# A change to a kernel

A Trainium2 kernel in raw Bass. Each change is traced through the code before it is run; then its result is given, and at the end why.

## The inputs

The reference program's inputs, by name, type and shape:

~~~text
x: float32 [4096, 256]
adj: float32 [4096, 4096]
L0_gnn_W: float32 [256, 256]
L0_gnn_b: float32 [256]
L1_gnn_weight: float32 [256, 256]
L2_gnn_weight: float32 [256, 256]
L2_gnn_bias: float32 [256]
~~~

## The kernel

This version passes the check below. Parts that the changes do not touch are left out, as marked.

~~~python
import concourse.bass as bass
from concourse import mybir
from contextlib import ExitStack
P = 128
F32 = mybir.dt.float32
F16 = mybir.dt.float16
BF16 = mybir.dt.bfloat16
I32 = mybir.dt.int32
ALU = mybir.AluOpType
ACT = mybir.ActivationFunctionType
AX = mybir.AxisListType
RMAX = bass.bass_isa.ReduceOp.max
# ... lines 13 to 17 left out
GSC = 2.0 ** 10
VSC = 16.0
# ... lines 20 to 31 left out
def since(eng, sem, count):
    if count > 0:
        eng.wait_ge(sem, count)
def gnn_kernel(nc, x, adj, w0, b0, w1, w2, bias2, out):
    N, D = x.shape
    NB = N // P
    C = D // P
    GB = 4
    NG = NB // GB
    GW = GB * P
    QW = N // 4
    assert D == 256 and N == 4096
# ... lines 44 to 46 left out
    at_dram = nc.dram_tensor("at_dram", (NG, P, NB * GW), BF16, kind="Internal").ap()
    at_t = at_dram.rearrange("g p (t c) -> g p t c", c=GW)
    with ExitStack() as ctx:
        def sb(name, shape, dt):
            return ctx.enter_context(nc.sbuf_tensor(name, shape, dt))
        sem = {n: ctx.enter_context(nc.semaphore(n)) for n in SEMS}
# ... lines 53 to 55 left out
        a1_loaded = [ctx.enter_context(nc.semaphore(f"a1_loaded{i}")) for i in range(7)]
        c1_loaded = [ctx.enter_context(nc.semaphore(f"c1_loaded{i}")) for i in range(3)]
        c2_loaded = [ctx.enter_context(nc.semaphore(f"c2_loaded{i}")) for i in range(3)]
        a3_loaded = [ctx.enter_context(nc.semaphore(f"a3_loaded{i}")) for i in range(8)]
        xs = sb("xs", [P, NB, D], F32)
        val_hi0 = sb("val_hi0", [P, NB, D + 2], F16)
        val_lo0 = sb("val_lo0", [P, NB, D], F16)
# ... lines 63 to 69 left out
        hnt = sb("hnt", [P, 2, C, N], F16)
        y0 = hnt[:, :, :, :].rearrange("p a c n -> p (a c n)").bitcast(F32).rearrange("p (t d) -> p t d", d=D)
        junk = [y0[:, NB - 4 + i, :].bitcast(BF16) for i in range(4)]
        ring = sb("ring", [P, 8 * N], BF16)
        slot = [ring[:, i * N:(i + 1) * N].rearrange("p (t c) -> p t c", c=GW) for i in range(8)]
# ... lines 75 to 81 stand in the diff
        chunk1 = [ring[:, i * 2048:(i + 1) * 2048].rearrange("p (b c) -> p b c", b=GB) for i in range(3)]
        chunk2 = [ring[:, (3 + i) * 2048:(4 + i) * 2048].rearrange("p (b c) -> p b c", b=GB) for i in range(3)]
        temps = ring[:, 3 * N:5 * N]
        p1 = [temps[:, i * 1024:(i + 1) * 1024].bitcast(F32) for i in range(2)]
        p2t = [temps[:, (2 + i) * 1024:(3 + i) * 1024].bitcast(F32) for i in range(2)]
        hi2 = [temps[:, 4096 + i * 512:4608 + i * 512].bitcast(F16) for i in range(2)]
        lo2 = [temps[:, 5120 + i * 512:5632 + i * 512].bitcast(F16) for i in range(2)]
        w_all = sb("w_all", [P, 3 * C * D], F32)
# ... lines 90 to 96 stand in the diff
        hs = sb("hs", [P, 4 * D], F32)
# ... lines 98 to 103 stand in the diff
        ident_b = sb("ident_b", [P, P], BF16)
        small = sb("small", [P, 400], F32)
        taken = [0]
        def col(n):
            taken[0] += n
# ... lines 109 to 114 left out
        s1 = col(NB)
        f3 = col(NB)
        half = col(NB)
# ... lines 118 to 120 left out
        ve = [col(1) for _ in range(2)]
        rstd = [col(1) for _ in range(2)]
        ss = [col(1) for _ in range(2)]
        ssm = [col(1) for _ in range(2)]
        inv = [col(1) for _ in range(2)]
# ... lines 126 to 141 left out
        ps = ctx.enter_context(nc.psum_tensor("ps", [P, 8, 512], F32))
# ... lines 143 to 160 left out
        groups1 = [NG - 2, NG - 1] + list(range(NG - 2))
        tiles1 = [g * GB + b for g in groups1 for b in range(GB)]
        NT1 = NB * (NG - 2)
        START1 = [i * NT1 / (NB - GB) for i in range(NB)]
        first_after = {q: min(i for i in range(NB) if START1[i] >= NB * (q - 1)) for q in range(2, NG)}
        ident_before = {q: min(i for i in range(NB) if START1[i] >= NB * (q - 2) + 8 * (groups1[q] // 2) - 24)
# ... lines 167 to 172 stand in the diff
        NS = len(order)
        mirrored = [j >= (g + 1) * GB for g, j in order]
        n_mirrored = [sum(mirrored[:n]) for n in range(NS + 1)]
        opens = [n for n in range(NS) if order[n][1] == order[n][0] * GB] + [NS]
        def chunk_of(n):
# ... lines 178 to 192 left out
        def load_x(eng, i, quadrants):
            for a in quadrants:
                eng.dma_start(xs[32 * a:32 * a + 32, 8 * i:8 * i + 8, :],
                              x_q[a, :, 8 * i:8 * i + 8, :]).then_inc(x_loaded[i], 16)
        def store_at(eng, g, r):
            eng.dma_start(at_t[g, :, 8 * r:8 * r + 8, :],
                          at[g % 2][:, 8 * r:8 * r + 8, :]).then_inc(at_stored[g % 2], 16)
        def store_out(eng, done, k, n, quadrants):
            for a in quadrants:
                eng.dma_start(out_q[a, :, k:k + n, :], xs[32 * a:32 * a + 32, k:k + n, :]).then_inc(done, 16)
        block = ctx.enter_context(nc.Block())
        @block.sync
        def _(sp):
# ... lines 206 to 228 left out
            sp.dma_start(bias_bc, bias2.partition_broadcast(P)).then_inc(sem["bias_loaded"], 16)
# ... lines 230 to 233 left out
            for k in range(4 * (NG - 2)):
                g, r = k // 4, k % 4
                sp.wait_ge(sem["z_piece"], before[k] if k < 7 else piece_count(2 + (k - 7) // 4, (k - 7) % 4))
                sp.dma_start(slot1[k % 7], at_t[g, :, 8 * r:8 * r + 8, :]).then_inc(a1_loaded[k % 7], 16)
            def load_chunk(c):
                g, t = pairs[c]
                if c >= 3:
                    sp.wait_ge(sem["p1_done"], GB * (c - 2))
                sp.dma_start(chunk1[c % 3], at_t[g, :, t * GB:(t + 1) * GB, :]).then_inc(c1_loaded[c % 3], 16)
            def load_mirror_chunk(c):
                g, t = mirror_pairs[c]
                if c >= 3:
                    sp.wait_ge(sem["p2_done"], GB * (c - 2))
                sp.dma_start(chunk2[c % 3], at_t[t, :, g * GB:(g + 1) * GB, :]).then_inc(c2_loaded[c % 3], 16)
            sp.wait_ge(sem["z_piece"], piece_count(7, 1))
            load_chunk(0)
            load_chunk(1)
            sp.wait_ge(sem["z_piece"], piece_count(7, 2))
            load_chunk(2)
            load_mirror_chunk(0)
# ... lines 254 to 261 stand in the diff
                if done2 < len(mirror_pairs) and pairs[c][0] != pairs[c][1]:
                    load_mirror_chunk(done2)
# ... lines 264 to 272 stand in the diff
            sp.wait_ge(sem["pv2_done"], n_mirrored[NS])
            for k in range(6, 8):
                sp.dma_start(slot3[k], at_t[1, :, 8 * (k - 4):8 * (k - 3), :]).then_inc(a3_loaded[k], 16)
            for k in range(8, 4 * NG):
                g, r = (k - 8) // 4, k % 4
# ... lines 278 to 281 left out
                sp.dma_start(slot3[k % 8], at_t[k // 4, :, 8 * (k % 4):8 * (k % 4) + 8, :]).then_inc(a3_loaded[k % 8], 16)
# ... lines 283 to 290 left out
        def _(pool):
            pool.memset(ident_f[:, :], 0.0).then_inc(sem["ident_zero"], 1)
            pool.memset(ident_b[:, :], 0.0).then_inc(sem["ident_zero"], 1)
            pool.memset(half, -0.5).then_inc(sem["half_set"], 1)
            pool.memset(one, 1.0).then_inc(sem["one_set"], 1)
            pool.memset(deg, 0.0).then_inc(sem["deg_zero"], 1)
            pool.memset(val_hi0[:, :, D:D + 1], 1.0).then_inc(sem["ones_set"], 1)
            pool.wait_ge(sem["ident_zero"], 2)
            pool.affine_select(out=ident_f[:, :], in_=ident_f[:, :], compare_op=ALU.not_equal, fill=1.0,
                               base=0, pattern=[[-1, P]], channel_multiplier=1).then_inc(sem["ident_f"], 1)
# ... lines 301 to 308 left out
            def inverse_root(g):
# ... lines 310 to 313 left out
                nc.gpsimd.tensor_tensor(dinv[:, g * GB:(g + 1) * GB], dinv[:, g * GB:(g + 1) * GB], half[:, 0:GB],
                                        ALU.pow).then_inc(sem["dinv_ready"], 1)
            pool.wait_ge(sem["one_set"], 1)
            pool.wait_ge(sem["deg_zero"], 1)
            for g in range(NG - 1):
                pool.wait_ge(sem["dsum_done"], 3 * (g + 1))
                pool.wait_ge(sem["asum_done"], 20 * (g + 1))
                since(pool, sem["deg_added"], g)
                nc.gpsimd.tensor_tensor(deg, deg, part[g % 2], ALU.add).then_inc(sem["deg_added"], 1)
# ... lines 323 to 325 left out
            for i, (t, n) in enumerate(batches1):
# ... lines 327 to 329 left out
                nc.gpsimd.tensor_tensor(rstd4[i % 2][:, 0:n], ve4[i % 2][:, 0:n], half[:, 0:n],
                                        ALU.pow).then_inc(sem["rstd1_ready"], 1)
            pool.wait_ge(sem["r3_clamped"], 1)
            nc.gpsimd.tensor_tensor(f3, f3, half, ALU.pow).then_inc(sem["r3_ready"], 1)
            def add_identity(q):
                g = groups1[q]
# ... lines 336 to 338 left out
                else:
                    k = 4 * (q - 2) + g // 2
                    pool.wait_ge(a1_loaded[k % 7], 16 * (k // 7 + 1))
                for b in range(GB):
                    t = g * GB + b
                    a = at[q][:, t, :] if q < 2 else slot1[k % 7][:, t % 8, :]
                    nc.gpsimd.tensor_tensor(a[:, b * P:(b + 1) * P], a[:, b * P:(b + 1) * P], ident_b[:, :],
                                            ALU.add).then_inc(sem["ident_added"], 1)
            add_identity(0)
# ... lines 348 to 363 stand in the diff
        @block.vector
        def _(dve):
            dve.wait_ge(sem["w_loaded"], 48)
            for l in range(3):
                nc.vector.tensor_reduce(wpart[:, l:l + 1], w[:, l, :, :], AX.XY, ALU.max,
                                        apply_absolute_value=True).then_inc(sem["wmax_part"], 1)
            dve.wait_ge(sem["b_loaded"], 16)
            nc.vector.tensor_reduce(wpart[:, 3:4], bias_bc, AX.X, ALU.max,
                                    apply_absolute_value=True).then_inc(sem["wmax_part"], 1)
            def stats0(t):
# ... lines 374 to 376 left out
                since(dve, sem["aggr0_done"], t - 1)
                nc.vector.bn_stats(bn[t % 2], xs[:, t, :]).then_inc(sem["bn0_done"], 1)
                dve.wait_ge(sem["bn0_done"], t + 1)
                nc.vector.bn_aggr(mv4[i % 2][:, b, :], bn[t % 2]).then_inc(sem["aggr0_done"], 1)
                if b == GB - 1:
                    dve.wait_ge(sem["aggr0_done"], t + 1)
                    nc.vector.tensor_scalar(ve4[i % 2], mv4[i % 2][:, :, 1], 1.0, LN_EPS,
                                            ALU.mult, ALU.add).then_inc(sem["var0_ready"], 1)
            def shift0(i):
                dve.wait_ge(sem["rstd0_ready"], i + 1)
                since(dve, sem["h0_done"], (i - 1) * GB)
                nc.vector.scalar_tensor_tensor(nm4[i % 2], mv4[i % 2][:, :, 0], -1.0, rstd4[i % 2],
                                               ALU.mult, ALU.mult).then_inc(sem["nm0_ready"], 1)
# ... lines 390 to 404 left out
            nc.vector.tensor_scalar(thr, p2i[:, 2:3], NORM_EPS * VSC, None, ALU.mult).then_inc(sem["thr_step"], 1)
# ... lines 406 to 448 left out
            nc.vector.tensor_tensor(thr, thr, thr, ALU.mult).then_inc(sem["thr_step"], 1)
# ... lines 450 to 500 left out
            def scales1(i):
# ... lines 502 to 506 left out
                nc.vector.scalar_tensor_tensor(rd4[i % 2][:, 0:n], rstd4[i % 2][:, 0:n], GSC, dinv[:, t0:t0 + n],
                                               ALU.mult, ALU.mult).then_inc(sem["rd1_ready"], 1)
                dve.wait_ge(sem["rd1_ready"], i + 1)
                nc.vector.scalar_tensor_tensor(nm4[i % 2][:, 0:n], mv4[i % 2][:, 0:n, 0], -1.0, rd4[i % 2][:, 0:n],
                                               ALU.mult, ALU.mult).then_inc(sem["nm1_ready"], 1)
            def low1(i):
                t0, n = batches1[i]
                for t in range(t0, t0 + n):
                    dve.wait_ge(sem["hi1_ready"], t + 1)
                    nc.vector.tensor_tensor(g_lo[:, t, :], h1[t % 4], g_hi[:, t, :], ALU.subtract).then_inc(sem["g_ready"], 1)
# ... lines 517 to 528 left out
            nc.vector.tensor_scalar(s1, dinv, p2[:, 1:2], 1.0 / VSC, ALU.mult, ALU.mult).then_inc(sem["s1_ready"], 1)
            dve.wait_ge(sem["r3_ready"], 1)
            nc.vector.tensor_scalar(f3, f3, 1.0, None, ALU.add).then_inc(sem["f3_a"], 1)
            dve.wait_ge(sem["f3_a"], 1)
            nc.vector.tensor_tensor(tmp, row, f3, ALU.mult).then_inc(sem["f3_b"], 1)
# ... lines 534 to 536 left out
            nc.vector.scalar_tensor_tensor(f3, f3, 1.0 / VSC, tmp, ALU.mult, ALU.mult).then_inc(sem["f3_ready"], 1)
            def z_low(q):
                for c in range(C):
                    dve.wait_ge(sem["zhi_done"], C * q + c + 1)
                    nc.vector.scalar_tensor_tensor(z_lo[q % 2][c], ps[:, 2 * (q % 2) + c, :], 1.0 / GSC, z_hi[q % 2][c],
                                                   ALU.mult, ALU.subtract).then_inc(sem["zlo_done"], 1)
# ... lines 543 to 558 stand in the diff
                nc.vector.bn_stats(bn[u], xs[:, k, :]).then_inc(sem["bn2_done"], 1)
                dve.wait_ge(sem["bn2_done"], i + 1)
# ... lines 561 to 581 stand in the diff
                    dve.wait_ge(c1_loaded[c % 3], 16 * (c // 3 + 1))
                if n >= 2:
                    dve.wait_ge(sem["lo1_done"], n - 1)
                dve.wait_ge(sem["exp_done"], n + 1)
                nc.vector.scalar_tensor_tensor(p1[n % 2], chunk1[c % 3][:, r, :], ATTN_EPS, e_t[n % 3],
                                               ALU.add, ALU.mult).then_inc(sem["p1_done"], 1)
            def weights_low(n):
                dve.wait_ge(sem["hi1_done"], n + 1)
                nc.vector.scalar_tensor_tensor(lo1[n % 2], p1[n % 2], PSC, hi1[n % 2],
                                               ALU.mult, ALU.subtract).then_inc(sem["lo1_done"], 1)
            def mirror_weights(n):
                m, c, r = n_mirrored[n], mirror_chunk_of(n), order[n][1] % GB
# ... lines 594 to 597 left out
                dve.wait_ge(sem["t_done"], m + 1)
                nc.vector.scalar_tensor_tensor(p2t[m % 2].rearrange("p (b i) -> p b i", i=P),
                                               chunk2[c % 3][:, :, r * P:(r + 1) * P], ATTN_EPS,
                                               ps[:, 6, :].rearrange("p (b i) -> p b i", i=P),
                                               ALU.add, ALU.mult).then_inc(sem["p2_done"], 1)
            def mirror_low(n):
                m = n_mirrored[n]
                dve.wait_ge(sem["hi2_done"], m + 1)
                nc.vector.scalar_tensor_tensor(lo2[m % 2], p2t[m % 2], PSC, hi2[m % 2],
                                               ALU.mult, ALU.subtract).then_inc(sem["lo2_done"], 1)
            def add_mirror(n):
                (g, j), m = order[n], n_mirrored[n]
                dve.wait_ge(sem["pv2_done"], m + 1)
                if g == 0:
                    nc.vector.tensor_copy(acc[:, j, :], ps[:, 7, 0:D + 1]).then_inc(sem["acc_added"], 1)
                else:
                    dve.wait_ge(sem["acc_added"], m - NB + (g + 1) * GB)
                    nc.vector.tensor_tensor(acc[:, j, :], acc[:, j, :], ps[:, 7, 0:D + 1], ALU.add).then_inc(sem["acc_added"], 1)
# ... lines 616 to 623 left out
            def group_tail(g, i):
                b, u = (i - 1) % GB, g % 2
                k = g * GB + b
                if i == 0:
# ... lines 628 to 631 left out
                    nc.vector.tensor_scalar(rsc, rden, p2[:, 2:3], 1.0 / VSC, ALU.mult, ALU.mult).then_inc(sem["rsc_ready"], 1)
                elif i <= 4:
                    dve.wait_ge(sem["rsc_ready"], g + 1)
                    dve.wait_ge(sem["x_biased"], NB)
                    nc.vector.scalar_tensor_tensor(xs[:, k, :], acc[:, k, 0:D], rsc[:, b:b + 1], xs[:, k, :],
                                                   ALU.mult, ALU.add).then_inc(sem["x3_done"], 1)
                elif i <= 8:
                    dve.wait_ge(sem["x3_done"], k + 1)
                    since(dve, sem["aggr3_done"], k - 1)
                    nc.vector.bn_stats(bn[b % 2], xs[:, k, :]).then_inc(sem["bn3_done"], 1)
                    dve.wait_ge(sem["bn3_done"], k + 1)
                    since(dve, sem["h3_done"], (g - 1) * GB)
                    nc.vector.bn_aggr(mv4[u][:, b, :], bn[b % 2]).then_inc(sem["aggr3_done"], 1)
                elif i == 9:
                    dve.wait_ge(sem["aggr3_done"], (g + 1) * GB)
                    nc.vector.tensor_scalar(ve4[u], mv4[u][:, :, 1], 1.0 / VSC ** 2, LN_EPS / VSC ** 2,
                                            ALU.mult, ALU.add).then_inc(sem["var3_ready"], 1)
                elif i == 10:
                    dve.wait_ge(sem["rstd3_ready"], g + 1)
                    nc.vector.scalar_tensor_tensor(nm4[u], mv4[u][:, :, 0], -1.0, rstd4[u],
                                                   ALU.mult, ALU.mult).then_inc(sem["nm3_ready"], 1)
                else:
# ... lines 654 to 656 left out
                    nc.vector.tensor_tensor(g_lo[:, k, :], xn[b % 2], g_hi[:, k, :],
                                            ALU.subtract).then_inc(sem["lo3_done"], 1)
            weights(0)
            weights_low(0)
            for n in range(NS):
                if n + 1 < NS:
                    weights(n + 1)
                if mirrored[n]:
                    mirror_low(n)
                if n + 1 < NS:
# ... lines 667 to 672 stand in the diff
                for i in tail_at(n):
                    group_tail(order[n][0] - 1, i)
                if n + 1 < NS and mirrored[n + 1]:
                    mirror_weights(n + 1)
            for i in range(tail_at(NS - 1)[-1] + 1, TAIL):
# ... lines 678 to 681 left out
            for k in range(NB):
                dve.wait_ge(sem["acc_done3"], k + 1)
                nc.vector.scalar_tensor_tensor(xs[:, k, :], ps[:, 4 * (1 - k // GB % 2) + k % GB, 0:D], f3[:, k:k + 1],
                                               xs[:, k, :], ALU.mult, ALU.add).then_inc(sem["epi_done3"], 1)
        @block.scalar
        def _(act):
            def column_sum(g, t, width):
# ... lines 689 to 692 left out
                since(act, sem["asum_done"], n - 3)
                nc.scalar.activation(junk[n % 4][:, 0:width], at[g % 2][:, t, 0:width], ACT.Copy,
                                     accum_out=part[g % 2][:, t:t + 1]).then_inc(sem["asum_done"], 1)
            for s in range(STEPS0 + 1):
                if s < NB:
                    i, b = s // GB, s % GB
                    act.wait_ge(sem["nm0_ready"], 2 * (i + 1))
                    since(act, sem["tp0_done"], s - 1)
                    nc.scalar.activation(xn[s % 2], xs[:, s, :], ACT.Relu, bias=nm4[i % 2][:, b:b + 1],
                                         scale=rd4[i % 2][:, b:b + 1]).then_inc(sem["h0_done"], 1)
                if 1 <= s < NB + 1:
                    t = s - 1
                    act.wait_ge(sem["tp0_done"], t + 1)
                    since(act, sem["o0_done"], t - 1)
                    nc.scalar.activation(ht[t % 2], ps[:, 4 + t % 2, 0:D], ACT.Copy).then_inc(sem["ht0_ready"], 1)
                if 2 <= s < NB + 2:
# ... lines 709 to 712 left out
                    nc.scalar.activation(val_hi0[:, t, 0:D], ps[:, 6 + t % 2, 0:D], ACT.Copy,
                                         scale=wsc).then_inc(sem["hi0_done"], 1)
# ... lines 715 to 718 left out
            nc.scalar.activation(w1_hi, w[:, 1, :, :], ACT.Copy).then_inc(sem["w1_high"], 1)
# ... lines 720 to 725 left out
            for i, (t0, n) in enumerate(batches1):
                act.wait_ge(sem["nm1_ready"], i + 1)
                for b in range(n):
                    t = t0 + b
                    since(act, sem["g_ready"], t - 3)
                    nc.scalar.activation(h1[t % 4], xs[:, t, :], ACT.Relu, bias=nm4[i % 2][:, b:b + 1],
                                         scale=rd4[i % 2][:, b:b + 1]).then_inc(sem["h1_done"], 1)
                    act.wait_ge(sem["h1_done"], t + 1)
                    nc.scalar.activation(g_hi[:, t, :], h1[t % 4], ACT.Copy).then_inc(sem["hi1_ready"], 1)
            def z_high(q):
                for c in range(C):
                    act.wait_ge(sem["z_piece"], piece_count(q, 3))
                    if q >= 2:
                        act.wait_ge(sem["o1_done"], GB * (q - 1))
                    nc.scalar.activation(z_hi[q % 2][c], ps[:, 2 * (q % 2) + c, :], ACT.Copy,
                                         scale=1.0 / GSC).then_inc(sem["zhi_done"], 1)
# ... lines 742 to 771 stand in the diff
                    act.wait_ge(sem["p1_done"], n - 2)
                    if mirrored[n - 3]:
                        act.wait_ge(sem["t_done"], n_mirrored[n - 3] + 1)
                nc.scalar.activation(e_t[n % 3], ps[:, 4 + n % 2, :], ACT.Exp, scale=1.0 / VSC ** 2).then_inc(sem["exp_done"], 1)
            def weights_high(n):
                act.wait_ge(sem["p1_done"], n + 1)
                since(act, sem["pv1_done"], n - 1)
                nc.scalar.activation(hi1[n % 2], p1[n % 2], ACT.Copy, scale=PSC).then_inc(sem["hi1_done"], 1)
            def mirror_high(n):
                m = n_mirrored[n]
                act.wait_ge(sem["p2_done"], m + 1)
                since(act, sem["pv2_done"], m - 1)
                nc.scalar.activation(hi2[m % 2], p2t[m % 2], ACT.Copy, scale=PSC).then_inc(sem["hi2_done"], 1)
            def next_values(k):
                g, b = k // GB, k % GB
                act.wait_ge(sem["nm3_ready"], g + 1)
                since(act, sem["lo3_done"], k - 1)
                nc.scalar.activation(xn[k % 2], xs[:, k, :], ACT.Relu, bias=nm4[g % 2][:, b:b + 1],
                                     scale=rstd4[g % 2][:, b:b + 1]).then_inc(sem["h3_done"], 1)
                act.wait_ge(sem["h3_done"], k + 1)
                nc.scalar.activation(g_hi[:, k, :], xn[k % 2], ACT.Copy).then_inc(sem["hi3_done"], 1)
            exps(0)
            weights_high(0)
            exps(1)
# ... lines 796 to 801 stand in the diff
                    if 10 <= i < 14:
                        next_values((order[n][0] - 1) * GB + i - 10)
                if n + 1 < NS and mirrored[n + 1]:
                    mirror_high(n + 1)
            for i in range(max(10, tail_at(NS - 1)[-1] + 1), 14):
# ... lines 807 to 817 left out
        def _(pe):
            pe.wait_ge(sem["ident_f"], 1)
            pe.wait_ge(sem["w_loaded"], 48)
            def block0(k, t):
                lhs = at[k // GB % 2][:, t, (k % GB) * P:(k % GB + 1) * P]
                nc.tensor.matmul(ps[:, k % 8, 0:D + 1], lhs, val_hi0[:, t, 0:D + 1], start=(t == 0), stop=False)
                last = nc.tensor.matmul(ps[:, k % 8, 0:D], lhs, val_lo0[:, t, :], start=False, stop=(t == NB - 1))
                if t == NB - 1:
                    last.then_inc(sem["acc_done0"], 1)
            for s in range(max(NB + 1, len(early))):
                if s < NB:
                    pe.wait_ge(sem["h0_done"], s + 1)
                    since(pe, sem["ht0_ready"], s - 1)
                    for c in range(C):
                        last = nc.tensor.transpose(ps[:, 4 + s % 2, c * P:(c + 1) * P], xn[s % 2][:, c * P:(c + 1) * P], ident_f[:, :])
                    last.then_inc(sem["tp0_done"], 1)
                if 1 <= s < NB + 1:
# ... lines 835 to 837 left out
                    for c in range(C):
                        last = nc.tensor.matmul(ps[:, 6 + t % 2, 0:D], ht[t % 2][:, c * P:(c + 1) * P], w[:, 0, c, :],
                                                start=(c == 0), stop=(c == C - 1))
                    last.then_inc(sem["o0_done"], 1)
# ... lines 842 to 847 left out
            for k in range(GB, NB):
                pe.wait_ge(sem["tr_done"], 4 * k + 4)
                pe.wait_ge(sem["lo0_done"], NB)
                since(pe, sem["y_saved"], k - 7)
                for t in range(NB):
                    block0(k, t)
            def aggregate(q, src, t):
                bank = 2 * (q % 2)
                for c in range(C):
                    nc.tensor.matmul(ps[:, bank + c, :], g_hi[:, t, c * P:(c + 1) * P], src, start=(t == 0), stop=False)
                    last = nc.tensor.matmul(ps[:, bank + c, :], g_lo[:, t, c * P:(c + 1) * P], src,
                                            start=False, stop=(t == NB - 1))
                if t % 8 == 7:
                    last.then_inc(sem["z_piece"], 1)
                return last
            pe.wait_ge(sem["y_saved"], NB - GB)
            for t in range(NB - GB):
                pe.wait_ge(sem["g_ready"], t + 1)
                for q in range(2):
                    if t == groups1[q] * GB:
                        pe.wait_ge(sem["ident_added"], GB * (q + 1))
                    aggregate(q, at[q][:, t, :], t)
            pe.wait_ge(sem["ident_added"], 2 * GB)
            for q in range(2):
# ... lines 872 to 922 stand in the diff
                        transposes_n(i)
                    if T == starts[i] + 3:
# ... lines 925 to 939 stand in the diff
                        last = nc.tensor.matmul(ps[:, 4 + n % 2, :], hnt[:, a, c, j * P:(j + 1) * P],
                                                hnt[:, b, c, g * GW:(g + 1) * GW],
                                                start=(c == 0 and (a, b) == (0, 0)),
                                                stop=(c == C - 1 and (a, b) == (1, 0)))
                last.then_inc(sem["s_done"], 1)
# ... lines 945 to 950 stand in the diff
                    block_sum(b, hi1[n % 2][:, b * P:(b + 1) * P], 0, j, j == g * GB, False)
# ... lines 952 to 961 stand in the diff
            def mirror_weighted(n):
# ... lines 963 to 968 stand in the diff
                                            start=False, stop=(b == GB - 1))
                last.then_inc(sem["pv2_done"], 1)
# ... lines 971 to 976 stand in the diff
                if n + 1 < NS and mirrored[n + 1]:
                    mirror(n + 1)
                if mirrored[n]:
                    mirror_weighted(n)
            def layer3(g, b, t):
                k = 4 * g + t // 8
                last = block_sum(4 * (1 - g % 2) + b, slot3[k % 8][:, t % 8, b * P:(b + 1) * P], 1, t, t == 0, t == NB - 1)
                if t == NB - 1:
                    last.then_inc(sem["acc_done3"], 1)
                return last
            pe.wait_ge(sem["exp_done"], NS)
            pe.wait_ge(sem["p2_done"], n_mirrored[NS])
            pe.wait_ge(sem["acc_added"], n_mirrored[NS])
            for g in range(NG):
# ... lines 991 to 994 left out
                for r in range(4):
                    k = 4 * g + r
                    pe.wait_ge(a3_loaded[k % 8], 16 * (k // 8 + 1))
                    if r < 3:
                        for t in range(8 * r, 8 * r + 8):
                            if g == 0:
                                pe.wait_ge(sem["lo3_done"], t + 1)
                            for b in range(GB):
                                last = layer3(g, b, t)
                        last.then_inc(sem["piece_done3"], 1)
                    else:
                        for b in range(GB):
                            for t in range(8 * r, 8 * r + 8):
                                if g == 0:
                                    pe.wait_ge(sem["lo3_done"], t + 1)
                                last = layer3(g, b, t)
# ... lines 1011 to 1026 left out
~~~

## The check

Each version is built for the chip and then run in the instruction-level simulator with its race detector on. The run must end, and the outputs must be finite and agree with the reference within bounds. A version can fail by a data race, a semaphore race, a deadlock, NaN or inf, wrong values, a read of memory that it has not written, or a refusal by the build. The simulator fills memory that was never written with NaN and refuses most reads of bytes that still belong to an earlier tile.

## Change 1, to the kernel above

~~~diff
--- before.py
+++ after.py
@@ -75,7 +75,7 @@
         at = [ring[:, i * 4 * N:(i + 1) * 4 * N].rearrange("p (t c) -> p t c", c=GW) for i in range(2)]
         order7 = (0, 1, 5, 2, 6, 3, 7)
         slot1 = [slot[i] for i in order7]
-        slot3 = [slot[i] for i in (5, 6, 7, 2, 0, 1, 3, 4)]
+        slot3 = [slot[i] for i in (5, 7, 2, 0, 1, 6, 3, 4)]
         z16 = ring[:, 4 * N:5 * N].bitcast(F16)
         z_hi = [[z16[:, (4 * v + c) * GW:(4 * v + c + 1) * GW] for c in range(C)] for v in range(2)]
         z_lo = [[z16[:, (4 * v + 2 + c) * GW:(4 * v + 3 + c) * GW] for c in range(C)] for v in range(2)]
@@ -90,7 +90,7 @@
         w = w_all[:, :].rearrange("p (l c d) -> p l c d", l=3, c=C)
         w1_hi = w_all[:, 0:256].bitcast(F16).rearrange("p (c d) -> p c d", c=C)
         w1_lo = w_all[:, 256:512].bitcast(F16).rearrange("p (c d) -> p c d", c=C)
-        e_t = [w_all[:, i * 512:(i + 1) * 512] for i in range(3)]
+        e_t = [ring[:, 6 * N + i * 1024:6 * N + (i + 1) * 1024].bitcast(F32) for i in range(3)]
         misc = sb("misc", [P, 3 * D], F32)
         xn = [misc[:, i * D:(i + 1) * D] for i in range(2)]
         bias_bc = misc[:, 2 * D:3 * D]
@@ -98,6 +98,9 @@
         ht = [hs[:, i * D:(i + 1) * D] for i in range(2)]
         s32 = [hs[:, (2 + i) * D:(3 + i) * D] for i in range(2)]
         h1 = [hs[:, i * D:(i + 1) * D] for i in range(4)]
+        late = ring[:, 7 * N:7 * N + 2048].bitcast(F32)
+        ht_late = [late[:, i * D:(i + 1) * D] for i in range(2)]
+        s32_late = [late[:, (2 + i) * D:(3 + i) * D] for i in range(2)]
         hi1 = [hs[:, i * 256:(i + 1) * 256].bitcast(F16) for i in range(2)]
         lo1 = [hs[:, (2 + i) * 256:(3 + i) * 256].bitcast(F16) for i in range(2)]
         ident_f = sb("ident_f", [P, P], F32)
@@ -167,6 +170,28 @@
                         for q in range(3, NG)}
         def piece_count(q, r):
             return 2 * r + q + 1 if q < 2 else 4 * q + r + 1
+        FIRST_LATE = NB - GB
+        late_at = {"project1": {0: 28, 1: 29, 2: 30, 9: 31}, "transposes2": {2: 28, 3: 29, 6: 30, 11: 31},
+                   "project2": {3: 28, 4: 29, 8: 30, 12: 31}, "transposes_n": {0: 27, 5: 28, 7: 29, 10: 30, 14: 31}}
+        def ht_of(i):
+            return ht[i % 2] if i < FIRST_LATE else ht_late[i % 2]
+        late_banks = {}
+        for n in range(NB):
+            bank = 6
+            for kind in ("transposes_n", "transposes2", "project2", "project1"):
+                if n in late_at[kind]:
+                    late_banks[kind, late_at[kind][n]] = bank
+                    bank = 13 - bank
+        def bank_1(i):
+            return late_banks.get(("project1", i), 4)
+        def bank_t(i):
+            return late_banks.get(("transposes2", i), 5)
+        def bank_2(i):
+            return late_banks.get(("project2", i), 6)
+        def bank_n(i):
+            return late_banks.get(("transposes_n", i), 7)
+        def s32_of(i):
+            return s32[i % 2] if i < FIRST_LATE - 1 else s32_late[i % 2]
         pairs = [(g, t) for g in range(NG) for t in range(g, NG)]
         mirror_pairs = [p for p in pairs if p[0] != p[1]]
         order = [(g, j) for g in range(NG) for j in range(g * GB, NB)]
@@ -254,8 +279,7 @@
             load_mirror_chunk(1)
             load_mirror_chunk(2)
             sp.wait_ge(sem["z_piece"], piece_count(7, 3))
-            for k in range(3):
-                sp.dma_start(slot3[k], at_t[0, :, 8 * k:8 * k + 8, :]).then_inc(a3_loaded[k], 16)
+            sp.dma_start(slot3[0], at_t[0, :, 0:8, :]).then_inc(a3_loaded[0], 16)
             done2 = 3
             for c in range(3, len(pairs)):
                 load_chunk(c)
@@ -264,9 +288,14 @@
                     done2 += 1
             for c in range(done2, len(mirror_pairs)):
                 load_mirror_chunk(c)
+            sp.wait_ge(sem["hnt_ready"], NB)
+            sp.dma_start(slot3[1], at_t[0, :, 8:16, :]).then_inc(a3_loaded[1], 16)
             sp.wait_ge(sem["p2_done"], n_mirrored[NS])
+            sp.dma_start(slot3[2], at_t[0, :, 16:24, :]).then_inc(a3_loaded[2], 16)
+            sp.wait_ge(sem["p1_done"], NS - GB)
             sp.dma_start(slot3[3], at_t[0, :, 24:32, :]).then_inc(a3_loaded[3], 16)
             sp.wait_ge(sem["p1_done"], NS)
+            sp.wait_ge(sem["t_done"], n_mirrored[NS])
             for k in range(4, 6):
                 sp.dma_start(slot3[k], at_t[1, :, 8 * (k - 4):8 * (k - 3), :]).then_inc(a3_loaded[k], 16)
             sp.wait_ge(sem["lo1_done"], NS)
@@ -348,16 +377,30 @@
             add_identity(1)
             add_identity(2)
             pool.wait_ge(sem["bias_loaded"], 16)
-            for i, k in enumerate(tiles1):
+            def root_var2(i):
+                pool.wait_ge(sem["var2_ready"], i + 1)
+                nc.gpsimd.tensor_tensor(rstd[i % 2], ve[i % 2], half[:, 0:1], ALU.pow).then_inc(sem["rstd2_ready"], 1)
+            def add_bias(i):
+                k = tiles1[i]
+                pool.wait_ge(sem["xn2_ready"], i + 1)
+                nc.gpsimd.tensor_tensor(xs[:, k, :], xs[:, k, :], bias_bc, ALU.add).then_inc(sem["x_biased"], 1)
+            def root_norm(i):
+                pool.wait_ge(sem["ss_clamped"], i + 1)
+                nc.gpsimd.tensor_tensor(inv[i % 2], ssm[i % 2], half[:, 0:1], ALU.pow).then_inc(sem["inv_ready"], 1)
+            for i in range(FIRST_LATE):
                 for q in range(3, NG):
                     if ident_before[q] == i:
                         add_identity(q)
-                pool.wait_ge(sem["var2_ready"], i + 1)
-                nc.gpsimd.tensor_tensor(rstd[i % 2], ve[i % 2], half[:, 0:1], ALU.pow).then_inc(sem["rstd2_ready"], 1)
-                pool.wait_ge(sem["xn2_ready"], i + 1)
-                nc.gpsimd.tensor_tensor(xs[:, k, :], xs[:, k, :], bias_bc, ALU.add).then_inc(sem["x_biased"], 1)
-                pool.wait_ge(sem["ss_clamped"], i + 1)
-                nc.gpsimd.tensor_tensor(inv[i % 2], ssm[i % 2], half[:, 0:1], ALU.pow).then_inc(sem["inv_ready"], 1)
+                root_var2(i)
+                add_bias(i)
+                root_norm(i)
+            for n in range(max(late_at["transposes_n"]) + 1):
+                if n - 1 in late_at["project1"]:
+                    add_bias(late_at["project1"][n - 1])
+                if n in late_at["project1"]:
+                    root_var2(late_at["project1"][n])
+                if n in late_at["project2"]:
+                    root_norm(late_at["project2"][n])
             for g in range(NG):
                 pool.wait_ge(sem["var3_ready"], g + 1)
                 nc.gpsimd.tensor_tensor(rstd4[g % 2], ve4[g % 2], half[:, 0:GB], ALU.pow).then_inc(sem["rstd3_ready"], 1)
@@ -543,16 +586,10 @@
             def hnt_low(i):
                 k = tiles1[i]
                 dve.wait_ge(sem["hnhi_ready"], i + 1)
-                nc.vector.tensor_tensor(hnt[:, 1, :, k * P:(k + 1) * P], ps[:, 7, 0:D].rearrange("p (c i) -> p c i", c=C),
+                nc.vector.tensor_tensor(hnt[:, 1, :, k * P:(k + 1) * P], ps[:, bank_n(i), 0:D].rearrange("p (c i) -> p c i", c=C),
                                         hnt[:, 0, :, k * P:(k + 1) * P], ALU.subtract).then_inc(sem["hnt_ready"], 1)
-            dve.wait_ge(sem["thr_step"], 2)
-            z_low(0)
-            z_low(1)
-            for i, k in enumerate(tiles1):
-                u = i % 2
-                for q in range(2, NG):
-                    if first_after[q] == i:
-                        z_low(q)
+            def residual2(i):
+                k, u = tiles1[i], i % 2
                 dve.wait_ge(sem["relu1"], i + 1)
                 nc.vector.tensor_tensor(xs[:, k, :], xs[:, k, :], xn[u], ALU.add).then_inc(sem["epi_done1"], 1)
                 dve.wait_ge(sem["epi_done1"], i + 1)
@@ -561,21 +598,37 @@
                 nc.vector.bn_aggr(mv[u], bn[u]).then_inc(sem["aggr2_done"], 1)
                 dve.wait_ge(sem["aggr2_done"], i + 1)
                 nc.vector.tensor_scalar(ve[u], mv[u][:, 1:2], 1.0, LN_EPS, ALU.mult, ALU.add).then_inc(sem["var2_ready"], 1)
-                if i > 0:
-                    hnt_low(i - 1)
+            def normalize2(i):
+                k, u = tiles1[i], i % 2
                 dve.wait_ge(sem["rstd2_ready"], i + 1)
                 nc.vector.tensor_scalar(xn[u], xs[:, k, :], mv[u][:, 0:1], rstd[u],
                                         ALU.subtract, ALU.mult).then_inc(sem["xn2_ready"], 1)
+            def values2(i):
+                k, u = tiles1[i], i % 2
                 dve.wait_ge(sem["s2_ready"], i + 1)
-                nc.vector.tensor_copy(val_hi0[:, k, 0:D], s32[u]).then_inc(sem["hi2_ready"], 1)
+                nc.vector.tensor_copy(val_hi0[:, k, 0:D], s32_of(i)).then_inc(sem["hi2_ready"], 1)
                 dve.wait_ge(sem["sumsq_ready"], i + 1)
                 nc.vector.tensor_tensor(ssm[u], ss[u], thr, ALU.max).then_inc(sem["ss_clamped"], 1)
                 dve.wait_ge(sem["hi2_ready"], i + 1)
-                nc.vector.tensor_tensor(val_lo0[:, k, :], s32[u], val_hi0[:, k, 0:D], ALU.subtract).then_inc(sem["val2_ready"], 1)
+                nc.vector.tensor_tensor(val_lo0[:, k, :], s32_of(i), val_hi0[:, k, 0:D], ALU.subtract).then_inc(sem["val2_ready"], 1)
+            def unit_rows(i):
                 dve.wait_ge(sem["inv_ready"], i + 1)
                 dve.wait_ge(sem["val2_ready"], i + 1)
-                nc.vector.tensor_scalar(s32[u], s32[u], inv[u], VSC, ALU.mult, ALU.mult).then_inc(sem["hn_ready"], 1)
-            hnt_low(NB - 1)
+                nc.vector.tensor_scalar(s32_of(i), s32_of(i), inv[i % 2], VSC, ALU.mult, ALU.mult).then_inc(sem["hn_ready"], 1)
+            dve.wait_ge(sem["thr_step"], 2)
+            z_low(0)
+            z_low(1)
+            for i in range(FIRST_LATE):
+                for q in range(2, NG - 1):
+                    if first_after[q] == i:
+                        z_low(q)
+                residual2(i)
+                if i > 0:
+                    hnt_low(i - 1)
+                normalize2(i)
+                values2(i)
+                unit_rows(i)
+            z_low(NG - 1)
             def weights(n):
                 c, r = chunk_of(n), order[n][1] % GB
                 if r == 0:
@@ -667,6 +720,16 @@
                     weights_low(n + 1)
                 if n > 0 and mirrored[n - 1]:
                     add_mirror(n - 1)
+                if n in late_at["transposes_n"]:
+                    hnt_low(late_at["transposes_n"][n])
+                if n - 1 in late_at["project1"]:
+                    normalize2(late_at["project1"][n - 1])
+                if n - 1 in late_at["project2"]:
+                    unit_rows(late_at["project2"][n - 1])
+                if n in late_at["project2"]:
+                    values2(late_at["project2"][n])
+                if n in late_at["project1"]:
+                    residual2(late_at["project1"][n])
                 if n + 1 in opens:
                     for b in range(GB):
                         group_sum(order[n][0], b)
@@ -742,30 +805,37 @@
             def hnt_high(i):
                 k = tiles1[i]
                 act.wait_ge(sem["tn_done"], i + 1)
-                nc.scalar.activation(hnt[:, 0, :, k * P:(k + 1) * P], ps[:, 7, 0:D].rearrange("p (c i) -> p c i", c=C),
+                nc.scalar.activation(hnt[:, 0, :, k * P:(k + 1) * P], ps[:, bank_n(i), 0:D].rearrange("p (c i) -> p c i", c=C),
                                      ACT.Copy).then_inc(sem["hnhi_ready"], 1)
             act.wait_ge(sem["s1_ready"], 1)
+            def relu_out1(i):
+                act.wait_ge(sem["o1_done"], i + 1)
+                since(act, sem["tp2_done"], i - 1)
+                nc.scalar.activation(xn[i % 2], ps[:, bank_1(i), 0:D], ACT.Relu,
+                                     scale=s1[:, tiles1[i]:tiles1[i] + 1]).then_inc(sem["relu1"], 1)
+            def relu_rows2(i):
+                act.wait_ge(sem["tp2_done"], i + 1)
+                since(act, sem["o2_done"], i - 1)
+                nc.scalar.activation(ht_of(i), ps[:, bank_t(i), 0:D], ACT.Relu).then_inc(sem["ht2_ready"], 1)
+            def copy_out2(i):
+                act.wait_ge(sem["o2_done"], i + 1)
+                since(act, sem["tn_done"], i - 1)
+                nc.scalar.activation(s32_of(i), ps[:, bank_2(i), 0:D], ACT.Copy).then_inc(sem["s2_ready"], 1)
+                act.wait_ge(sem["s2_ready"], i + 1)
+                nc.scalar.activation(ps[:, bank_2(i), 0:D], ps[:, bank_2(i), 0:D], ACT.Square,
+                                     accum_out=ss[i % 2]).then_inc(sem["sumsq_ready"], 1)
             z_high(0)
             z_high(1)
-            for i, k in enumerate(tiles1):
-                u = i % 2
-                for q in range(2, NG):
+            for i in range(FIRST_LATE):
+                for q in range(2, NG - 1):
                     if first_after[q] == i:
                         z_high(q)
-                act.wait_ge(sem["o1_done"], i + 1)
-                since(act, sem["tp2_done"], i - 1)
-                nc.scalar.activation(xn[u], ps[:, 4, 0:D], ACT.Relu, scale=s1[:, k:k + 1]).then_inc(sem["relu1"], 1)
+                relu_out1(i)
                 if i > 0:
                     hnt_high(i - 1)
-                act.wait_ge(sem["tp2_done"], i + 1)
-                since(act, sem["o2_done"], i - 1)
-                nc.scalar.activation(ht[u], ps[:, 5, 0:D], ACT.Relu).then_inc(sem["ht2_ready"], 1)
-                act.wait_ge(sem["o2_done"], i + 1)
-                since(act, sem["tn_done"], i - 1)
-                nc.scalar.activation(s32[u], ps[:, 6, 0:D], ACT.Copy).then_inc(sem["s2_ready"], 1)
-                act.wait_ge(sem["s2_ready"], i + 1)
-                nc.scalar.activation(ps[:, 6, 0:D], ps[:, 6, 0:D], ACT.Square, accum_out=ss[u]).then_inc(sem["sumsq_ready"], 1)
-            hnt_high(NB - 1)
+                relu_rows2(i)
+                copy_out2(i)
+            z_high(NG - 1)
             def exps(n):
                 act.wait_ge(sem["s_done"], n + 1)
                 if n >= 3:
@@ -796,6 +866,14 @@
             for n in range(NS):
                 if n + 1 < NS:
                     weights_high(n + 1)
+                if n in late_at["transposes_n"]:
+                    hnt_high(late_at["transposes_n"][n])
+                if n in late_at["transposes2"]:
+                    relu_rows2(late_at["transposes2"][n])
+                if n in late_at["project2"]:
+                    copy_out2(late_at["project2"][n])
+                if n in late_at["project1"]:
+                    relu_out1(late_at["project1"][n])
                 if n + 2 < NS:
                     exps(n + 2)
                 for i in tail_at(n):
@@ -872,51 +950,61 @@
                 for t in range(NB - GB, NB):
                     pe.wait_ge(sem["g_ready"], t + 1)
                     aggregate(q, at[q][:, t, :], t)
-            def project1(i):
+            def bank_free(n):
+                if n is not None:
+                    for kind, done in (("project1", "relu1"), ("transposes2", "ht2_ready"),
+                                       ("project2", "val2_ready"), ("transposes_n", "hnt_ready")):
+                        past = [i for m, i in late_at[kind].items() if m < n]
+                        pe.wait_ge(sem[done], past[-1] + 1 if past else FIRST_LATE - (kind == "transposes_n"))
+                    since(pe, sem["p2_done"], n_mirrored[n + 1])
+            def project1(i, n=None):
                 q, b = i // GB, i % GB
                 pe.wait_ge(sem["zlo_done"], C * (q + 1))
                 pe.wait_ge(sem["w1_low"], 1)
                 since(pe, sem["relu1"], i)
+                bank_free(n)
                 for c in range(C):
                     zh, zl = z_hi[q % 2][c][:, b * P:(b + 1) * P], z_lo[q % 2][c][:, b * P:(b + 1) * P]
-                    nc.tensor.matmul(ps[:, 4, 0:D], zh, w1_hi[:, c, :], start=(c == 0), stop=False)
-                    nc.tensor.matmul(ps[:, 4, 0:D], zh, w1_lo[:, c, :], start=False, stop=False)
-                    last = nc.tensor.matmul(ps[:, 4, 0:D], zl, w1_hi[:, c, :], start=False, stop=(c == C - 1))
+                    nc.tensor.matmul(ps[:, bank_1(i), 0:D], zh, w1_hi[:, c, :], start=(c == 0), stop=False)
+                    nc.tensor.matmul(ps[:, bank_1(i), 0:D], zh, w1_lo[:, c, :], start=False, stop=False)
+                    last = nc.tensor.matmul(ps[:, bank_1(i), 0:D], zl, w1_hi[:, c, :], start=False, stop=(c == C - 1))
                 last.then_inc(sem["o1_done"], 1)
-            def transposes2(i):
+            def transposes2(i, n=None):
                 pe.wait_ge(sem["xn2_ready"], i + 1)
                 since(pe, sem["ht2_ready"], i)
+                bank_free(n)
                 for c in range(C):
-                    last = nc.tensor.transpose(ps[:, 5, c * P:(c + 1) * P], xn[i % 2][:, c * P:(c + 1) * P], ident_f[:, :])
+                    last = nc.tensor.transpose(ps[:, bank_t(i), c * P:(c + 1) * P], xn[i % 2][:, c * P:(c + 1) * P], ident_f[:, :])
                 last.then_inc(sem["tp2_done"], 1)
-            def project2(i):
+            def project2(i, n=None):
                 pe.wait_ge(sem["ht2_ready"], i + 1)
                 since(pe, sem["sumsq_ready"], i)
+                bank_free(n)
                 for c in range(C):
-                    last = nc.tensor.matmul(ps[:, 6, 0:D], ht[i % 2][:, c * P:(c + 1) * P], w[:, 2, c, :],
+                    last = nc.tensor.matmul(ps[:, bank_2(i), 0:D], ht_of(i)[:, c * P:(c + 1) * P], w[:, 2, c, :],
                                             start=(c == 0), stop=(c == C - 1))
                 last.then_inc(sem["o2_done"], 1)
-            def transposes_n(i):
+            def transposes_n(i, n=None):
                 pe.wait_ge(sem["hn_ready"], i + 1)
                 since(pe, sem["hnt_ready"], i)
+                bank_free(n)
                 for c in range(C):
-                    last = nc.tensor.transpose(ps[:, 7, c * P:(c + 1) * P], s32[i % 2][:, c * P:(c + 1) * P], ident_f[:, :])
+                    last = nc.tensor.transpose(ps[:, bank_n(i), c * P:(c + 1) * P], s32_of(i)[:, c * P:(c + 1) * P], ident_f[:, :])
                 last.then_inc(sem["tn_done"], 1)
             pe.wait_ge(sem["y_saved"], NB)
             pe.wait_ge(sem["scaled_w"], 3)
             starts = [int(v) for v in START1]
-            for T in range(starts[-1] + 10):
-                if T < NT1:
-                    q, t = 2 + T // NB, T % NB
-                    k = T // 8
-                    if t == 0:
-                        pe.wait_ge(sem["zlo_done"], C * (q - 1))
-                    if t % 8 == 0:
-                        pe.wait_ge(a1_loaded[k % 7], 16 * (k // 7 + 1))
-                        if t // 8 == groups1[q] // 2:
-                            pe.wait_ge(sem["ident_added"], GB * (q + 1))
-                    aggregate(q, slot1[k % 7][:, t % 8, :], t)
-                for i in range(NB):
+            for T in range(NT1):
+                q, t = 2 + T // NB, T % NB
+                k = T // 8
+                if t == 0:
+                    pe.wait_ge(sem["zlo_done"], C * (q - 1))
+                if t % 8 == 0:
+                    pe.wait_ge(a1_loaded[k % 7], 16 * (k // 7 + 1))
+                    if t // 8 == groups1[q] // 2:
+                        pe.wait_ge(sem["ident_added"], GB * (q + 1))
+                aggregate(q, slot1[k % 7][:, t % 8, :], t)
+                for i in range(FIRST_LATE):
                     if T == starts[i]:
                         project1(i)
                     if T == starts[i] + 8:
@@ -925,15 +1013,16 @@
                         transposes2(i)
                     if T == starts[i] + 5:
                         project2(i)
-            pe.wait_ge(sem["hnt_ready"], NB)
-            pe.wait_ge(sem["val2_ready"], NB)
             def block_sum(bank, lhs, v, t, start, stop):
                 hi, lo, n = (g_hi, g_lo, D) if v else (val_hi0, val_lo0, D + 1)
                 nc.tensor.matmul(ps[:, bank, 0:n], lhs, hi[:, t, 0:n], start=start, stop=False)
                 return nc.tensor.matmul(ps[:, bank, 0:D], lhs, lo[:, t, :], start=False, stop=stop)
+            position = {k: i for i, k in enumerate(tiles1)}
             def scores(n):
                 g, j = order[n]
                 since(pe, sem["exp_done"], n - 1)
+                if g == 0:
+                    pe.wait_ge(sem["hnt_ready"], max(position[t] for t in [j] + list(range(GB))) + 1)
                 passes = [(0, 0), (0, 1), (1, 0)]
                 for c in range(C):
                     for a, b in passes:
@@ -945,6 +1034,10 @@
             def weighted(n):
                 g, j = order[n]
                 pe.wait_ge(sem["lo1_done"], n + 1)
+                if g == 0:
+                    pe.wait_ge(sem["val2_ready"], position[j] + 1)
+                if n == 0:
+                    pe.wait_ge(sem["zlo_done"], C * NG)
                 for b in range(GB):
                     if j == g * GB and g > 0:
                         pe.wait_ge(sem["group_out"], (g - 1) * GB + b + 1)
@@ -952,10 +1045,17 @@
                     last = nc.tensor.matmul(ps[:, b, 0:D + 1], lo1[n % 2][:, b * P:(b + 1) * P], val_hi0[:, j, 0:D + 1],
                                             start=False, stop=(j == NB - 1))
                 last.then_inc(sem["pv1_done"], 1)
+            def late_evicted(n):
+                if n <= max(late_at["transposes_n"]) + 1:
+                    for kind, done in (("project1", "relu1"), ("transposes2", "ht2_ready"),
+                                       ("project2", "val2_ready"), ("transposes_n", "hnt_ready")):
+                        past = [i for m, i in late_at[kind].items() if m < n]
+                        pe.wait_ge(sem[done], past[-1] + 1 if past else FIRST_LATE - 1)
             def mirror(n):
                 m = n_mirrored[n]
                 pe.wait_ge(sem["exp_done"], n + 1)
                 since(pe, sem["p2_done"], m)
+                late_evicted(n)
                 for b in range(GB):
                     last = nc.tensor.transpose(ps[:, 6, b * P:(b + 1) * P], e_t[n % 3][:, b * P:(b + 1) * P], ident_f[:, :])
                 last.then_inc(sem["t_done"], 1)
@@ -963,6 +1063,7 @@
                 g, m = order[n][0], n_mirrored[n]
                 pe.wait_ge(sem["lo2_done"], m + 1)
                 since(pe, sem["acc_added"], m)
+                late_evicted(n)
                 for b in range(GB):
                     block_sum(7, hi2[m % 2][:, b * P:(b + 1) * P], 0, g * GB + b, b == 0, False)
                     last = nc.tensor.matmul(ps[:, 7, 0:D + 1], lo2[m % 2][:, b * P:(b + 1) * P], val_hi0[:, g * GB + b, 0:D + 1],
@@ -971,6 +1072,14 @@
             scores(0)
             scores(1)
             for n in range(NS):
+                if n in late_at["transposes_n"]:
+                    transposes_n(late_at["transposes_n"][n], n)
+                if n in late_at["transposes2"]:
+                    transposes2(late_at["transposes2"][n], n)
+                if n in late_at["project2"]:
+                    project2(late_at["project2"][n], n)
+                if n in late_at["project1"]:
+                    project1(late_at["project1"][n], n)
                 if n + 2 < NS:
                     scores(n + 2)
                 weighted(n)
~~~

### Trace

1. Hunks in order.
   - `slot3` becomes (5,7,2,0,1,6,3,4).
   - `e_t` moves from `w_all` to slot 6, elements 6N..6N+3071.
   - `late`, `ht_late` and `s32_late` are new in slot 7, first 2048 elements.
   - `late_at` and the bank helpers are added.
   - The sync loads of `slot3` are re-ordered, with new waits.
   - Pool splits its loop at 28 and gains a late loop.
   - DVE splits its loop into `residual2`, `normalize2`, `values2` and `unit_rows`, and calls them late.
   - ACT does likewise.
   - PE gains `bank_free` and `late_evicted`, runs T only to 191, and loses its `hnt_ready`/`val2_ready` NB waits.

2. Is every tile still issued once? `START1[i]` = 6.857i, so `starts[27]` = 185. Its project1 falls at T=185, transposes2 at 188, project2 at 190, and transposes_n at 193, outside `range(NT1)` = 0..191. `transposes_n: {0: 27, ...}` picks that one up. `starts[26]` = 178 gives 186, inside. DVE and ACT run `hnt_low`/`hnt_high` up to 26 early and 27, 28..31 late. The counts stay in order.

3. z for q=7: `first_after[7]` would be 28 (28·6.857 = 192), so moving it behind the 28-trip loop keeps its place. `z_high(7)` needs `z_piece` 32 and `o1_done` 24; both come from the T loop. Late project1 reads z version 7%2 = 1, slot 4 elements 2048..4095. `hi2`/`lo2` sit at slot 4 elements 0..2047, version 0, last read by project1(27). `mirror_high(4)` waits on `p2_done`, which needs `t_done`, after those matmuls on PE. No overlap.

4. Slots 6 and 7. `order7` puts slot 6 at k=4, 11, 18 and slot 7 at k=6, 13, 20. The last read of slot 7 is T=160..167. First writer of `late`: `copy_out2(27)` into `s32_late[1]`, after `o2_done` 28, issued at T=190. The Trainium skill's TensorE page states that matmuls start and complete in program order, so the reads are done. `exps(0)` waits `s_done` 1, later than k=18.

5. Does `hs` free up in time? `lo1[0]` covers `s32[0]`, last held by tile 26; DVE passed `hnt_low(26)`, which required `tn_done` 27. `lo1[1]` covers `s32[1]`, last tile 25, because `i < FIRST_LATE - 1` sends 27 away. `hi1` covers `ht`, last read by project2(27); ACT waited `o2_done` 28 in `copy_out2(27)`.

6. Banks by hand.
   - n=0: tn27→6, p1(28)→7.
   - n=1: p1(29)→6.
   - n=2: t2(28)→6, p1(30)→7.
   - n=3: t2(29)→6, p2(28)→7.
   - From n=4 each trip has one late operation, always bank 6.

   At n=0, `bank_free(0)` asks `relu1` 28, `ht2_ready` 28, `val2_ready` 28, `hnt_ready` 27. Bank 6 last held project2(27) and the in-place Square. `val2_ready` is raised after `dve.wait_ge(sem["sumsq_ready"], i + 1)`, so Square is done. Bank 7 last held transposes_n(26), covered by 27.

7. Scores use banks 4 and 5, and now start with only `hnt_ready` 12. Can they overwrite unread data of tile 27? project2(27) waited `ht2_ready` 28, so bank 5 was read. transposes2(27) waited `xn2_ready` 28, which follows `relu1` 28, so bank 4 was read. Banks 2 and 3 of q=7 are protected by `pe.wait_ge(sem["zlo_done"], C * NG)` before weighted(0).

8. Mirror against late use. Mirrored n begin at 4. mirror(4) issues in trip 3 into bank 6; `late_evicted(4)` asks `relu1` 31, `ht2_ready` 30, `val2_ready` 29, `hnt_ready` 28, covering every use up to n=3, bank 7 too for `mirror_weighted(4)`. Trip 4's project2(29) writes bank 6 after `p2_done` `n_mirrored[5]` = 1, so mirror(4) has been read. Last: tn31 at n=14, and mirror(15) still enters `late_evicted` (15 <= 15) with `hnt_ready` 32.

9. Deadlock, first trips. p1(28) at n=0 → ACT `relu_out1(28)` → DVE `residual2(28)` → Pool `root_var2(28)` → DVE n=1 `normalize2(28)` → PE n=2 t2(28) → ACT n=2 → PE n=3 p2(28) → ACT n=3 → DVE n=3 `values2(28)` → Pool n=3 `root_norm(28)` → DVE n=4 `unit_rows(28)` → PE n=5 tn28. Trip 3 is tight: mirror(4) waits `val2_ready` 29, given by DVE in trip 3 before `mirror_weights(4)` waits `t_done`. ACT's `copy_out2(28)` precedes `exps(5)`, whose scores follow project2(28) on PE. No cycle.

10. Middle and last trips. n=9: p1(31); ACT's `since tp2_done` 30 was met at n=3. Pool n=9 root, DVE n=10 `normalize2(31)`, Pool n=10 bias, PE n=11 t2, n=12 p2, DVE n=13 `unit_rows(31)`, PE n=14 tn31. Pool order at n=3 is `add_bias(30)` then `root_norm(28)`; DVE runs `normalize2(30)` before `values2(28)`. Consistent. In trip 5 DVE's `add_mirror(4)` precedes `hnt_low(28)`; it needs `pv2_done` 1, issued by PE in trip 4 behind mirror(5), whose `val2_ready` 30 came in DVE trip 4. It advances.

11. Double buffers. `relu_out1(30)` into `xn[0]` waits `tp2_done` 29; PE issues t2(28) before p1(30) in trip 2. `copy_out2(29)` into `s32_late[1]` waits `tn_done` 28. `copy_out2(30)` waits `tn_done` 29, which also follows the reads of `ss[0]`. `rstd`, `inv` and `ssm` are each separated by the `rstd2_ready` and `inv_ready` waits.

12. Removed PE waits. Late tiles 28..31 are k=20..23. scores(20) is issued in trip 18 with `hnt_ready` 29; weighted(20) waits `val2_ready` 29. For g≥1 the n=20..23 waits have already required 32 on the same queue. mirror_weighted for g=0 reads tiles 0..3, positions 8..11, waited at n=0..3.

13. The `slot3` loads.
   - Slot 5 after `z_piece` 32 (k=23).
   - Slot 7 after `hnt_ready` 32, which follows every reader of `late`.
   - Slot 2 after all `p2_done` (chunk2 ends).
   - Slot 0 after `p1_done` 140: chunks c=33 and 34 occupy it, and the last, c=35, is `chunk1[2]` at 4096..6143, slot 1.
   - Slots 1 and 6 after `p1_done` 144 and all `t_done`; `e_t` readers are DVE weights and PE mirror, both covered.
   - Slots 3 and 4 follow `lo1_done` NS and all `pv2_done`.

   The reuse waits for k≥8 are left out and index `slot3` by k%8, unaltered.

14. `w_all` is no longer overwritten, so `w1_hi`, `w1_lo` and `w[:, 2]` survive for late projections. Operands stay legal: Pool touches only SBUF, and fp32 views start on 4-byte boundaries. No new allocation.

15. No fault was found. The riskiest access is the late use of bank 6 between mirror(n) and mirror(n+1), closed by `since(pe, sem["p2_done"], n_mirrored[n + 1])` and by `late_evicted`. The forecast is a pass; the remaining doubt lies in lines left out.

Verdict before the run: it passes the check (chance of passing: 88 in 100).

### Result

The version passed the check. It also gave the right result on a Trainium2 chip.

## Why change 1 passed

A near version failed with a data race:

~~~text
RaceCondition: Single-core race (core 0)
WRITE(hs) without proper synchronization with prior op READ(hs) which is PE instruction #3547, but this WRITE is only synchronized with PE instructions through #3546.
Prior Instruction I-12386 :  PE Matmult wait:S[hnt_ready]>=27 out=[dt.float32@ps_set+3072:[[4096, 128], [1, 128]]] in=[dt.float32@ident_f_set:[[128, 128], [1, 128]], dt.float32@hs_set+768:[[1024, 128], [1, 128]]] start_tensor_calc=True stop_tensor_calc=True is_transpose=True tile_size=(128, 128) tile_position=(0, 0) 
[cut]
~~~

From that version to this one:

~~~diff
--- before.py
+++ after.py
@@ -192,5 +192,5 @@
             return late_banks.get(("transposes_n", i), 7)
         def s32_of(i):
-            return s32[i % 2] if i < FIRST_LATE else s32_late[i % 2]
+            return s32[i % 2] if i < FIRST_LATE - 1 else s32_late[i % 2]
         pairs = [(g, t) for g in range(NG) for t in range(g, NG)]
         mirror_pairs = [p for p in pairs if p[0] != p[1]]
~~~

The tightest place is tile 27. Its `transposes_n` falls at T = 185 + 8 = 193, outside `range(NT1)`, so PE issues it in trip 0, after `scores(0)` and `scores(1)`. In DVE's trip 0, `weights_low(1)` stands before `hnt_low(27)`, so nothing in that order makes the `lo1[1]` write wait for the transposes. `lo1[1]` is `hs` columns 768 to 1023, which are also `s32[1]`.

The deciding line is `return s32[i % 2] if i < FIRST_LATE - 1 else s32_late[i % 2]`: tile 27 goes to slot 7. `s32[1]` then ends with tile 25, and DVE has already passed `hnt_low(26)`.

The near version kept tile 27 in `s32[1]`. Its message names a PE transpose reading `hs_set+768` into `ps_set+3072` (bank 6) with `wait:S[hnt_ready]>=27`, which fits tile 27, c = 0. The writer is not named; `weights_low(1)` is likely, ordered only through the scores' matmuls just before.

The new place is safe as well: `s32_late[1]` is next written by `copy_out2(29)`, behind `since(act, sem["tn_done"], i - 1)`, here 28. Slot 7 is reloaded only after `hnt_ready` 32. The rule, that a write must be ordered after an earlier read of the same bytes, comes from the message.

The trace in hindsight. The forecast was right. Step 5 decided it: it gives `lo1[1]` as covering `s32[1]`, last tile 25, and names `i < FIRST_LATE - 1`, the line that differs in the near version. Steps 4, 11 and 13 close the new place.

Step 6, "From n=4 each trip has one late operation", is false: trip 13 has none, and trip 14 is the last.

Step 11, "separated by the `rstd2_ready` and `inv_ready` waits", is false for two of its three buffers. Rewriting `rstd[0]` is closed by `add_bias(28)` waiting `xn2_ready` 29 before `root_var2(30)`. Rewriting `inv[0]` is closed through `copy_out2(30)` waiting `tn_done` 29. It holds for `ssm`.

The run settles the doubt over left-out lines only for this simulated check; the chip result was given separately.

To carry over. When the last trips of a software pipeline move into the next phase, find the first tile whose last read crosses the boundary, which can be one earlier than the named split, and check that its scratch is not reused by the next phase before that read is waited for.
